# Transformer layer: attention, then a gated feed-forward by seven-product block multiplication

A Trainium2 kernel in raw Bass, and a series of changes to it. Each change is traced through the code, then its result is given.

`schedule()` lists every piece of work in `plan`, and each engine program walks that list and issues only its own steps, so plan order is queue order on every engine. Matrix products with the weights run as `product3`, three matmuls over operands that are split into a high part and a low part in float32r. After attention, step `e` forms seven combinations of the transposed activations per batch: batch 0 stays in `whole`, while batch 1 goes through `eb`, `eh` and `el` to the DRAM tensor `b_d` by `bst` and returns by `bload`. The gate and up products use these seven-fold combinations, and `down` makes 56 visits of 8 per block, fed by `hin`, `hsp`, `tload`, `tadd` and `tsp`. Buffers share addresses over time, and semaphores with cumulative counts, waited on through `Line.wait_ge`, order every hand-over between engines and DMAs.

## The inputs

The reference program's inputs, by name, type and shape:

~~~text
L0_attn_x: float32 [2, 1024, 1024]
L0_attn_attn_qkvw: float32 [1024, 3072]
L0_attn_attn_qkvb: float32 [3072]
L0_attn_attn_ow: float32 [1024, 1024]
L0_attn_attn_ob: float32 [1024]
L0_ffn_W_gate: float32 [2752, 1024]
L0_ffn_W_up: float32 [2752, 1024]
L0_ffn_W_down: float32 [1024, 2752]
~~~

## The kernel

This version passes the check below. Parts that the changes do not touch are left out, as marked.

~~~python
import concourse.bass as bass
from concourse import mybir
from contextlib import ExitStack
B, S, H, HEADS, HD, F = 2, 1024, 1024, 32, 32, 2752
P = 128
KT = H // P
TT = S // P
NF = (F + P - 1) // P
FL = F - (NF - 1) * P
GH = 8
NG = HEADS // GH
ALL = B * HEADS
VW = 66
NPU = 5
LAG = 3
LEAD = 48
PACE = 3
AHEAD = 11
EPS = 1e-5
SCALE = HD ** -0.5
POOL_PL = (1, 4, 7, 10, 13)
NU = NF - 1
CH = NF // 2
DP = TT // 2 * B
AHEAD_G = 5
RING = 7
NW = 3 * NG
FIRST = [(0,), (1,), (2, 3), (4, 5), (6, 7)]
PARTS = [[(0, 0)], [(1, 1), (0, 1), (0, 0)], [(1, 1), (0, 1)], [(0, 1), (0, 0)], [(1, 1), (0, 1), (0, 0), (1, 0)], [(1, 0)], [(1, 1)]]
TAKEN = [0, 2, 4, 6, 8, 10, 11, 11, 11]
PLACE = [(0, 1, 2, 3, 4, 5, 6), (1, 2, 4)]
WHOLE = (0, 3, 5, 6)
def schedule():
    steps, made, later, clock = [], {}, [], [0]
    def step(*s):
        steps.append(s)
        made[s] = clock[0]
    def defer(units, *s):
        later.append([units, s])
    follow = {}
    def due():
        clock[0] += 1
        for d in later:
            d[0] -= 1
        for d in [d for d in later if d[0] <= 0]:
            later.remove(d)
            step(*d[1])
            for units, s in follow.get(d[1][0], lambda *a: ())(*d[1][1:]):
                defer(units, *s)
    def until(*s):
        while s not in made:
            due()
# ... lines 53 to 69 left out
    def paired(n, i):
        for m in (2 * i, 2 * i + 1):
            for g in range(2):
                step("tr", n, m, g)
        step("e", n, i)
    def transposed(n, t):
        for g in range(2):
            step("tr", n, t, g)
            step("trh", n, t, g)
            step("trl", n, t, g)
    def norm(i):
        step("norm", i)
        for t in FIRST[i]:
            if t + 4 < TT:
                step("xload", t + 4)
    loads = [0]
    def loaded(i):
        while loads[0] <= min(i, B * NW - 1):
            n = loads[0]
            if n:
                until("wlo", n - 1, 3)
            step("wload", n)
            for q in range(4):
                defer(5 + (4 if n > 2 else 1) * q, "whi", n, q)
            loads[0] += 1
    groups = []
    def bank(rest=1):
        while len(groups) >= 2 and clock[0] < made.get(groups[-2], clock[0]) + rest:
            yield None
    def past(g):
        while g >= 2 and ("ctx", GH * (g - 1) - 1, TT - 1, 1) not in made:
            yield None
    def v_group(g):
        loaded(3 * g + 1)
        until("wlo", 3 * g, 3)
        yield from past(g)
        for t in range(TT):
            yield from v_tile(g, t)
        loaded(3 * g + 2)
    def v_tile(g, t):
        yield from bank()
        for k in range(KT):
            step("v", g, t, k)
            if k == KT - 1:
                groups.append(("vl", g, t))
                defer(2, "vh", g, t)
            yield 1.5
# ... lines 117 to 149 left out
    def turned(t):
        while ("nready", 1, t) not in made:
            yield None
        for g in range(2):
            yield from bank(2)
            step("tr", 1, t, g)
            groups.append(("trl", 1, t, g))
            defer(1, "trh", 1, t, g)
            yield 2
        if t + 5 < TT:
            defer(2, "nload", 1, t + 5)
    def second_batch():
        defer(5, "nload", 1, 4)
        yield from turned(2)
        loaded(NW + 1)
        yield from past(NG)
        for t in range(TT):
            yield from v_tile(NG, t)
            if t + 3 < TT:
                yield from turned(t + 3)
        loaded(NW + 2)
        yield from qk_chunk(KT, 0)
        yield from qk_chunk(KT, 1)
# ... lines 173 to 226 left out
    def background():
        for b in range(B):
            if b:
                yield from second_batch()
            for c in range(1, KT):
                if c % 2 == 0:
                    yield from v_group(NG * b + c // 2)
                yield from qk_chunk(KT * b + c, 0)
                yield from qk_chunk(KT * b + c, 1)
        yield from project(0)
    def run(steps_of):
        for _ in steps_of:
            due()
    def load_stack(j):
        if j < ALL:
            while ("qk", j // 4, 1, 1, KT - 1) not in made:
                more()
            for what in range(2):
                for half in range(2):
                    until("qkst", j // 4, what, half)
            step("stack", j)
    def scores(j, t, half):
        step("a", j, t, half)
        if t == TT - 1 and half == 1:
            step("mm", j)
            defer(2, "mrow", j)
# ... lines 253 to 282 left out
    def target(s):
        for (s0, w0), (s1, w1) in zip(marks, marks[1:]):
            if s <= s1:
                return w0 + (w1 - w0) * (s - s0) / (s1 - s0)
        return 1e9
    bg, spent = background(), 0
    def more():
        nonlocal spent
        w = next(bg)
        if w is None:
            due()
        else:
            spent += w
        return w
    def fill(s):
        nonlocal spent
        most = spent + 6
        while spent < min(target(s) + 4, most):
            w = next(bg, None)
            if w is None:
                break
            spent += w
# ... lines 305 to 315 left out
    def context(j, t, half):
        if t == 0 and half == 0:
            while ("v", j // GH, TT - 1, KT - 1) not in made:
                more()
            until("vl", j // GH, TT - 1)
        step("ctx", j, t, half)
        if t == TT - 1:
            step("u", j, half)
            if half == 1:
                defer(2, "ust", j)
                if j % 4 == 3:
                    sums.append(j // 4)
    def inverse(c):
        until("ust", 4 * c + 3)
        step("zin", c)
        defer(6 if c < B * KT - 1 else 4, "zinv", c)
# ... lines 332 to 379 left out
def products(u):
    return 3 if u % NF == NU else 7
def operands(u):
    return 2 if u % NF == NU else 7
def feed_forward(step):
# ... lines 385 to 387 left out
    follow = {}
    def then(u, q, *steps):
        follow.setdefault((u, q), []).extend(steps)
    for m in range(3, 7):
# ... lines 392 to 400 left out
        then(*at_, ("bload", PLACE[1][m]))
        then(*hi, ("bhi", 1, m))
        then(*lo, ("blo", 1, m))
    for q, at_ in ((0, (NU, 0)), (3, (NU, 1)), (5, (NU, 2)), (6, (NU, 2))):
        then(*at_, ("bload", q))
    late = B * NF
    for v in range(2):
        then(late - 5, 2 * v, ("hin", v))
        then(late - 4, 2 * v, ("hsp", v))
    then(late - 1, 0, ("hin", 2))
    then(late - 1, 2, ("hsp", 2))
    for f, at_ in enumerate([(late - 2, 1)] * 4 + [(late - 2, 2)] * 4 + [(late - 2, 4)] * 3):
        then(*at_, ("tload", f))
    for f, at_ in enumerate([(late - 2, q) for q in (3, 3, 4, 4, 5, 5, 6, 6)] + [(late - 1, 0), (late - 1, 0), (late - 1, 1)]):
        then(*at_, ("tsp", f))
    ready = []
    for i, (u, q) in enumerate(order):
        want = needs[min(i + AHEAD_G, len(order) - 1)]
        for v in (want[0] - 1, want[0]):
            for r in range(operands(v) if v >= 0 else 0):
# ... lines 421 to 446 left out
            else:
                step(*s)
    for s in ready:
        step("mul", *s)
    step("hs", hidden // 2 - 1)
    step("ast", hidden // 2 - 1)
    down(step)
def down(step):
    visits = 7 * DP
    for v in range(visits):
        q, j = divmod(v, DP)
        if 2 < v + 2 < visits:
            step("hsp", v + 2)
        if q < 6:
            for f in range(TAKEN[j], TAKEN[j + 1]):
                step("tload", CH * (q + 1) + f)
                if len(PARTS[q + 1]) > 1:
                    step("tadd", CH * (q + 1) + f)
            for f in range(TAKEN[j - 2], TAKEN[j - 1]) if j > 1 else ():
                step("tsp", CH * (q + 1) + f)
        for block in {2: "x", 4: "zu", 5: "y"}.get(q, ""):
            step("yin", block, j)
            step("yadd", block, j)
        step("y", v)
        if q == 4 and j:
            step("out", "z", j - 1)
        if q == 5:
            step("out", *("yx"[0], j - 1) if j else ("z", DP - 1))
            if j > 1:
                step("out", "x", j - 2)
        if q == 6:
            step("out", *[("x", DP - 2), ("x", DP - 1)][j] if j < 2 else ("u", j - 2))
            if j == 0:
                step("out", "y", DP - 1)
        if v + 3 < visits:
            step("hin", v + 3)
    for j in range(DP - 2, DP):
        step("out", "u", j)
def of_v(g, t):
    return g * TT + t + 1
def of_qk(c, what, half):
    return (c * 2 + what) * 2 + half + 1
def of_tile(j, t, half):
    return (j * TT + t) * 2 + half + 1
def of_split(i):
    return 4 * (i + 1)
def of_part(c, half):
    return 2 * c + half + 1
def of_tr(n, t, g):
    return (n * TT + t) * 2 + g + 1
def of_norm(n, t):
    return n * TT + t + 1
def of_rstd(n, i=0):
    return i + 1 if n == 0 else len(FIRST) + n
def of_o(n, half):
    return 2 * n + half + 1
def of_product(u, q):
    return u // NF * (7 * NU + 3) + u % NF * 7 + q + 1
def of_operand(u, q):
    return u // NF * (7 * NU + 2) + u % NF * 7 + q + 1
def of_sum(u, n):
    return u // NF * (7 * NU + 2) + u % NF * 7 + n + 1
def of_weights(u, n):
    return u // NF * 4 * NU + u % NF * 4 + n + 1
def of_hidden(u, half):
    return 2 * u + (half if u % NF < NU else 1 - half) + 1
def of_block(b, m):
    return 2 * (7 * b + m + 1)
def of_block_of(b, q):
    return of_block(b, PLACE[b].index(q))
def of_down(q, j, n=0):
    return (0, 0, DP, 2 * DP, 4 * DP, 5 * DP, 6 * DP)[q] + (2 * j + n if q == 3 else j) + 1
def of_combined(m):
    q, f = divmod(m, CH)
    return sum(CH * (len(p) - 1) for p in PARTS[:q]) + (f + 1) * (len(PARTS[q]) - 1)
def of_y_part(block, j):
    return {"x": j, "z": DP + 2 * j, "u": DP + 2 * j + 1, "y": 3 * DP + j}[block] + 1
def of_pair_hi(n, i):
    return 4 * (i + 1) if n == 2 else 16 + 6 * (i + 1)
def of_pair(n, i):
    return 4 * (i + 1) if n == 2 else 16 + 8 * (i + 1)
def on_pool(n):
    return n % 16 in POOL_PL and n // 16 < ALL - 1
def pool_lows(n):
    heads = min(n // 16, ALL - 1)
    return heads * len(POOL_PL) + (sum(m < n % 16 for m in POOL_PL) if heads < ALL - 1 else 0)
class Line:
    def __init__(self, engine, sems):
        self.engine, self.sems, self.passed = engine, sems, {}
    def wait_ge(self, name, n):
        if n > self.passed.get(name, 0):
            self.passed[name] = n
            self.engine.wait_ge(self.sems[name], n)
SEMS = ["d_const", "d_w", "g_wh", "v_wl", "p_tr", "a_xh", "v_xl", "v_st", "v_var", "a_sd", "v_rq", "v_n", "d_s", "v_ss",
        "p_v", "a_vh", "v_vl", "p_qk", "a_qh", "v_ql", "d_stg0", "d_stg1", "d_st0", "d_st1", "d_st2",
        "p_a", "v_mx", "v_mm", "p_m", "v_mh", "v_ml", "d_m0", "d_m1", "p_st", "a_p", "a_ph", "g_pl", "v_pl", "p_pv",
        "a_u", "d_u0", "d_u1", "d_z0", "d_z1", "v_r", "d_r0", "d_r1", "d_c0", "d_c1", "g_cs", "a_ch", "v_cl", "d_cs",
        "d_o0", "d_o1", "a_oh", "v_ol", "d_bo", "d_ct0", "d_ct1", "d_ct2", "d_xr0", "d_xr1", "d_xr2", "g_xr", "p_o", "v_o", "v_os",
        "d_ys0", "d_ys1", "d_ys2", "a_e", "v_e", "d_bs", "a_bh", "v_bl", "d_g0", "d_g1", "g_s", "a_gh", "v_gl",
        "p_g", "a_x", "v_po", "a_sl", "v_h", "g_hs", "v_ms", "g_t", "a_th", "v_tl", "a_sh", "v_sl", "a_dx", "v_dp", "g_y", "d_out", "p_y", "v_one"] + [f"d_x{t}" for t in range(4)] + [f"d_t{i}" for i in range(CH)] + [f"d_a{q}" for q in range(7)]
SEMS += [f"d_b{q}" for q in range(7)] + [f"d_h{i}" for i in range(3)] + [f"d_yi{i}" for i in range(4)] + [f"d_n{t}" for t in range(TT)]
def program(nc, x, wqkv, bqkv, wo, bo, wgu, wt, wd, ident, out):
    f32, f32r = mybir.dt.float32, mybir.dt.float32r
    ALU, ACT, AX = mybir.AluOpType, mybir.ActivationFunctionType, mybir.AxisListType
    ctx = ExitStack()
    with ctx:
        s = {name: ctx.enter_context(nc.semaphore(name)) for name in SEMS}
        ps = [ctx.enter_context(nc.psum_tensor(f"ps{i}", [P, 512], f32)) for i in range(8)]
        def sb(name, shape, dt=f32):
            return ctx.enter_context(nc.sbuf_tensor(name, shape, dt))
# ... lines 557 to 569 left out
        def at(name, kb, shape, dt=f32, start=None):
            return nc.alloc_sbuf_tensor_at(name, shape, dt, offset=(zone if start is None else start) + int(1024 * kb))
# ... lines 572 to 587 left out
        ln_n = [at(f"ln_n{i}", (40, 44, 120, 124)[i], [P, H]) for i in range(4)]
        ln_s = at("ln_s", 135, [P, H])
        turn = {1: [at(f"turn1_{t}", (145, 149, 141, 40, 44)[t % 5], [P, H]) for t in range(TT)],
                2: [at(f"turn2_{t}", 64 + 4 * (t % 2), [P, H]) for t in range(TT)],
                3: [at(f"turn3_{t}", 64 + 4 * (t % 2), [P, H]) for t in range(TT)]}
        ct = [at(f"ct{i}", (0, 8, 24)[i], [P, 2, KT, P], f32r) for i in range(3)]
        xr = [at(f"xr{i}", (145, 149, 44)[i], [P, H]) for i in range(3)]
        oraw = [at(f"oraw{i}", (32, 16)[i], [P, KT, 256]) for i in range(2)]
        bo_b = at("bo_b", 141, [P, H])
        eb = [at(f"eb{q}", 48 + 2 * q, [P, 4, P]) for q in range(7)]
        eh = [at(f"eh{i}", kb, [P, 4, P], f32r) for i, kb in enumerate((62, 128, 130, 132))]
        el = [at(f"el{i}", 48 + 2 * q, [P, 4, P], f32r) for i, q in enumerate(WHOLE)]
        bq = [(72, None), (88, None), (104, None)] + [(16 * i, base) for i in range(4)]
        bh = [at(f"bh{q}", kb, [P, 4, 512], f32r, start) for q, (kb, start) in enumerate(bq)]
        bl = [at(f"bl{q}", kb + 8, [P, 4, 512], f32r, start) for q, (kb, start) in enumerate(bq)]
        braw = [at(f"braw{q}", kb + 8, [P, 4, 512], f32, start) for q, (kb, start) in enumerate(bq)]
        whole = [at(f"whole{q}", kb, [P, 4, 512]) for q, kb in enumerate((80, 96, 112, 120, 128, 48, 56))]
        graw = [at(f"graw{i}", 16 + 8 * i, [P, 2, KT, P]) for i in range(2)]
        gh = [at(f"gh{i}", (32, 36, 40, 8, 12, 0, 4)[i], [P, 4, P], f32r) for i in range(RING)]
# ... lines 607 to 623 left out
        def internal(name, shape):
            return nc.dram_tensor(name, shape, f32, kind="Internal").ap()
# ... lines 626 to 634 left out
        plan = schedule()
        def halves(half):
            return slice(512 * half, 512 * half + 512)
        def tile_of(t):
            return slice(P * t, P * t + P)
        def tile_at(m):
            return 4 * (m % 2) + m // 2
        def tr_bank(n, t, g):
            return ps[4 * (n - 2) + 2 * (t % 2) + g]
        def last_use(u, q):
            return of_product(u, q if u % NF < NU else q + 1)
        split_order = [(u, q) for u in range(B * NF) for q in range(operands(u))]
        def ring_free(n):
            return last_use(*split_order[n - RING]) if n >= RING else 0
        def bank_read(n):
            b, r = divmod(n, 7 * NU + 3)
            u, q = b * NF + min(r // 7, NU), r - 7 * min(r // 7, NU)
            if q == 0:
                return "a_x", u + 1
            return "v_po", of_sum(u, q - 1 if q < 3 or u % NF == NU else q)
        def gu_operand(u, q):
            raw, (s0, s1) = graw[u % 2], gs[u % 2]
            if u % NF == NU:
                return raw[:, 0, 4 * q:4 * q + 4, :]
            return (raw[:, 0, 0:4, :], s1[:, :, :], raw[:, 1, 0:4, :], s0[:, :, :], raw[:, 1, 4:8, :], raw[:, 0, 4:8, :], s1[:, :, :])[q]
        def block_raw(b, m):
            return (braw if b else whole)[PLACE[b][m]]
        def parts_of(n, i):
            return [eb[q][:, :, :] if n == 3 else whole[q][:, :, tile_of(i)] for q in range(7)]
        def block_free(b, q):
            return of_product(NF * b - 2, q) if q in (1, 2, 4) else of_product(NF * b - 1, {0: 0, 3: 1, 6: 1, 5: 2}[q])
        def slice_free(m):
            u = B * NF - 1
            return of_product(u - 1, (1, 1, 1, 1, 2, 2, 2, 2, 4, 4, 4)[m]) if m < CH else of_product(u, 2)
        def slice_loads(m):
            return sum(len(PARTS[q]) for q in range(m // CH + 1))
        def slice_temps(m):
            return tt[(m - CH) % 3]
        def down_read(v):
            q, j = divmod(v, DP)
            return ("v_dp", of_down(q, j, 1)) if q else ("a_dx", j + 1)
        def pe_program(e):
            pe = Line(e, s)
            freed, groups = {}, 0
            a_free, scored = [("v_mx", 0), ("v_mx", 0)], 0
            def product3(dst, ah, al, bh, bl, k, last):
                e.matmul(dst, ah, bh, start=(k == 0), stop=False)
                e.matmul(dst, al, bh, start=False, stop=False)
                return e.matmul(dst, ah, bl, start=False, stop=last)
            for what, *at_ in plan:
                if what == "tr":
# ... lines 686 to 697 left out
                    else:
                        bk, src = tr_bank(n, t, g), turn[n][t]
                        if t >= 2:
                            pe.wait_ge("a_e", of_pair_hi(n, t // 2 - 1))
                            pe.wait_ge("v_e", of_pair(n, t // 2 - 1))
                        elif n == 2:
                            pe.wait_ge("a_ph", of_tile(ALL - 1, TT - 1, 1))
# ... lines 705 to 795 left out
                elif what == "g":
# ... lines 797 to 801 left out
                    else:
                        pe.wait_ge("a_e", of_pair_hi(2, 3))
                        pe.wait_ge("v_e", of_pair(2, 3))
                    if u % NF < NU:
                        terms = [(q, q)]
                    else:
                        terms = [[(0, 0)], [(0, 3), (1, 6)], [(1, 5)]][q]
                    for i, (w, x_) in enumerate(terms):
                        r = of_operand(u, w)
                        pe.wait_ge("v_gl", r)
                        if b and x_ in WHOLE:
                            pe.wait_ge(f"d_b{x_}", 32)
                        else:
                            pe.wait_ge("v_bl", of_block_of(b, x_))
                        sl = (r - 1) % RING
                        for k in range(4):
                            m = product3(bk[:, :], gh[sl][:, k, :], gl[sl][:, k, :], bh[x_][:, k, :], bl[x_][:, k, :], 4 * i + k,
                                         4 * i + k == 4 * len(terms) - 1)
                    m.then_inc(s["p_g"], 1)
                elif what == "y":
                    v, = at_
                    q, j = divmod(v, DP)
                    bk = ps[(v + 4) % 8]
                    if v >= 8:
                        pe.wait_ge(*down_read(v - 8))
                    elif v >= 4:
                        for n in range(1, 5):
                            pe.wait_ge(*bank_read(of_product(B * NF - 1, 2) - n))
                    else:
                        pe.wait_ge("a_e", of_pair_hi(3, 3))
                        pe.wait_ge("v_e", of_pair(3, 3))
                    pe.wait_ge("v_sl", v + 1)
                    for f in range(CH):
                        m = CH * q + f
                        pe.wait_ge("v_tl", m + 1)
                        a, z = m % (2 * CH), v % 3
                        i = product3(bk[:, :], sh[z][:, f, :], sl_[z][:, f, :], th[a][:, :], tl[a][:, :], f, f == CH - 1)
                    i.then_inc(s["p_y"], 1)
        def act_program(e):
            act = Line(e, s)
            for what, *at_ in plan:
# ... lines 843 to 851 left out
                elif what == "trh":
# ... lines 853 to 859 left out
                    act.wait_ge("p_tr", of_tr(n, t, g))
                    e.activation(xh[:, 4 * g:4 * g + 4, tile_of(t)], bk[:, :].rearrange("p (k c) -> p k c", k=4), ACT.Copy).then_inc(s["a_xh"], 1)
                elif what == "vh":
                    g, t = at_
# ... lines 864 to 870 left out
                elif what == "qh":
# ... lines 872 to 878 left out
                    bias = bqkv_c[:, KT * kind + c % KT:KT * kind + c % KT + 1]
                    e.activation(stg[sl][:, 0, :], ps[6 + bank_of["qk", c, kind, half]][:, :], ACT.Identity, bias=bias).then_inc(s["a_qh"], 1)
                elif what == "ones":
                    act.wait_ge("v_n", of_norm(0, TT - 1))
# ... lines 883 to 890 left out
                elif what == "u":
                    j, half = at_
                    act.wait_ge("p_pv", of_tile(j, TT - 1, half))
                    act.wait_ge(f"d_u{j % 2}", 48 * (j // 2))
                    e.activation(uu[j % 2][:, halves(half)], ps[4 + half][0:65, :], ACT.Copy).then_inc(s["a_u"], 1)
                elif what == "ch":
                    c, half = at_
# ... lines 898 to 902 left out
                elif what == "ohi":
                    i, n = at_
                    k, z = slice(2 * n, 2 * n + 2), slice(256 * i, 256 * i + 256)
                    act.wait_ge(f"d_o{i % 2}", 16 * (i // 2 + 1))
                    act.wait_ge("p_qk", of_qk(B * KT - 1, 1, i // 2))
                    act.wait_ge("p_v", of_v(B * NG - 1, TT - 1))
                    e.activation(xh[:, k, z], oraw[i % 2][:, k, :], ACT.Copy).then_inc(s["a_oh"], 1)
                elif what == "e":
                    n, i = at_
                    part = parts_of(n, i)
                    if n == 3:
                        act.wait_ge("v_bl", of_block(0, 6))
                        act.wait_ge("d_bs", 176 * i)
                    moves = ((0, 0, 0), (5, 0, 1), (2, 1, 0), (6, 1, 1))
                    for q, m, g in moves:
                        act.wait_ge("p_tr", of_tr(n, 2 * i + m, g))
                        src = tr_bank(n, m, g)[:, :].rearrange("p (k c) -> p k c", k=4)
                        to = eh[WHOLE.index(q)][:, :, :] if n == 3 and q in (5, 6) else part[q]
                        e.activation(to, src, ACT.Copy).then_inc(s["a_e"], 1)
                    if n == 3:
                        for k, q in enumerate((0, 3)):
                            act.wait_ge("v_e", of_pair(n, i) - 7)
                            e.activation(eh[k][:, :, :], part[q], ACT.Copy).then_inc(s["a_e"], 1)
                elif what == "bhi":
                    b, m = at_
                    q = PLACE[b][m]
                    if b:
                        act.wait_ge(f"d_b{q}", 16)
                        act.wait_ge("p_g", block_free(b, q))
                    else:
                        act.wait_ge("v_e", of_pair(2, 3))
                        act.wait_ge("p_o", of_o(B * TT - 1, 1) if q >= 3 else 0)
                    for i in range(2):
                        z = slice(2 * i, 2 * i + 2)
                        e.activation(bh[q][:, z, :], block_raw(b, m)[:, z, :], ACT.Copy).then_inc(s["a_bh"], 1)
                elif what == "gsp":
                    u, q = at_
                    n = of_operand(u, q) - 1
                    act.wait_ge(f"d_g{u % 2}", 16 * (u // 2 + 1))
                    if u % NF < NU and q in (1, 2, 3, 6):
                        act.wait_ge("g_s", of_weights(u, {1: 2, 2: 1, 3: 0, 6: 3}[q]))
                    act.wait_ge("p_g", ring_free(n))
                    if n < RING:
                        act.wait_ge("p_o", of_o(B * TT - (3, 1)[n > 4], 1))
                    e.activation(gh[n % RING][:, :, :], gu_operand(u, q), ACT.Copy).then_inc(s["a_gh"], 1)
                elif what == "g":
                    u, q = at_
                    if q == 0:
                        act.wait_ge("p_g", of_product(u, q))
                        act.wait_ge("v_h", of_hidden(u - 1, 0) if u else 0)
                        if u == 0:
                            act.wait_ge("d_ys2", 16 * 5)
                            act.wait_ge("v_os", B * TT - 1)
                        e.activation(gx[:, :], ps[(of_product(u, q) - 1) % 4][:, :], ACT.Copy).then_inc(s["a_x"], 1)
                elif what == "silu":
                    u, half = at_
                    if u % NF < NU:
                        src = (gx, gu)[half]
                        act.wait_ge("v_po", of_sum(u, 5 + half))
                        e.activation(src[:, :], src[:, :], ACT.Silu).then_inc(s["a_sl"], 1)
                    else:
                        act.wait_ge("v_po", of_sum(u, 1 - half))
                        act.wait_ge("v_ms", 2 * (u // NF + 1))
                        e.activation((gy, gz)[half][u % 2][P - FL:P, :], (gx, gu)[half][0:P - FL, :], ACT.Silu).then_inc(s["a_sl"], 1)
                elif what == "hsp":
                    v, = at_
                    act.wait_ge(f"d_h{v % 3}", 16 * (v // 3 + 1))
                    e.activation(sh[v % 3][:, :, :], sraw[v % 3][:, :, :], ACT.Copy).then_inc(s["a_sh"], 1)
                elif what == "tsp":
                    m, = at_
                    a = m % (2 * CH)
                    act.wait_ge(f"d_t{m % CH}", 16 * slice_loads(m))
                    if len(PARTS[m // CH]) > 1:
                        act.wait_ge("g_t", of_combined(m))
                    e.activation(th[a][:, :], traw[a][:, :], ACT.Copy).then_inc(s["a_th"], 1)
                elif what == "y":
                    v, = at_
                    if v < DP:
                        act.wait_ge("p_y", v + 1)
                        act.wait_ge("v_bl", of_block(1, 2))
                        e.activation(blocks["x"][v][:, :], ps[(v + 4) % 8][:, :], ACT.Copy).then_inc(s["a_dx"], 1)
        def dve_program(e):
            dve = Line(e, s)
# ... lines 986 to 1001 left out
            for what, *at_ in plan:
                if what == "norm":
                    i, = at_
                    tiles = FIRST[i]
                    for t in tiles:
                        dve.wait_ge(f"d_x{t % 4}", 16 * (t // 4 + 1))
                        for h in range(2):
                            e.bn_stats(st6[:, t, 6 * h:6 * h + 6], ln_x[t % 4][:, halves(h)]).then_inc(s["v_st"], 1)
# ... lines 1010 to 1119 left out
                elif what == "osum":
                    n, half = at_
                    z = halves(half)
                    dve.wait_ge("p_o", of_o(n, half))
                    dve.wait_ge("g_xr", n + 1)
                    e.tensor_tensor(xr[n % 3][:, z], ps[6 + bank_of["o", n, half]][:, :], xr[n % 3][:, z], ALU.add).then_inc(s["v_o"], 1)
                elif what == "e":
                    n, i = at_
                    first, copied = of_pair(n, i - 1) if i else 16 * (n - 2), of_pair_hi(n, i - 1) if i else 16 * (n - 2)
                    part = parts_of(n, i)
                    b12, b21, b22 = (tr_bank(n, m, g)[:, :].rearrange("p (k c) -> p k c", k=4) for m, g in ((1, 0), (0, 1), (1, 1)))
                    dve.wait_ge("d_bs", 176 * i if n == 3 else 0)
                    dve.wait_ge("p_tr", of_tr(n, 2 * i + 1, 1))
                    dve.wait_ge("a_e", copied + 3)
                    e.tensor_tensor(part[3], b12, part[0], ALU.subtract).then_inc(s["v_e"], 1)
                    dve.wait_ge("a_e", copied + 4)
                    e.tensor_tensor(part[2], b22, part[2], ALU.subtract).then_inc(s["v_e"], 1)
                    dve.wait_ge("v_e", first + 1)
                    e.tensor_tensor(part[1], b22, part[3], ALU.subtract).then_inc(s["v_e"], 1)
                    dve.wait_ge("v_e", first + 3)
                    e.scalar_tensor_tensor(part[4], b21, -1.0, part[1], ALU.mult, ALU.add).then_inc(s["v_e"], 1)
                    if n == 3:
                        e.tensor_tensor(el[2][:, :, :], b21, eh[2][:, :, :], ALU.subtract).then_inc(s["v_e"], 1)
                        e.tensor_tensor(el[3][:, :, :], b22, eh[3][:, :, :], ALU.subtract).then_inc(s["v_e"], 1)
                        for k, q in enumerate((0, 3)):
                            dve.wait_ge("a_e", copied + 5 + k)
                            e.tensor_tensor(el[k][:, :, :], part[q], eh[k][:, :, :], ALU.subtract).then_inc(s["v_e"], 1)
                elif what == "blo":
                    b, m = at_
                    q = PLACE[b][m]
                    for i in range(2):
                        z = slice(2 * i, 2 * i + 2)
                        dve.wait_ge("a_bh", of_block(b, m) - 1 + i)
                        e.tensor_tensor(bl[q][:, z, :], block_raw(b, m)[:, z, :], bh[q][:, z, :], ALU.subtract).then_inc(s["v_bl"], 1)
                elif what == "gsp":
                    u, q = at_
# ... lines 1156 to 1158 left out
                elif what == "g":
# ... lines 1160 to 1163 left out
                    bk = ps[(n - 1) % 4]
                    dve.wait_ge("p_g", n)
                    if u % NF == NU:
                        dve.wait_ge("a_x", u + 1)
# ... lines 1168 to 1243 left out
        def pool_program(e):
            pool = Line(e, s)
            for what, *at_ in plan:
# ... lines 1247 to 1277 left out
                elif what == "gs":
                    u, = at_
                    if u % NF < NU:
                        (a11, a12), (a21, a22) = ([graw[u % 2][:, kind, 4 * k:4 * k + 4, :] for k in range(2)] for kind in range(2))
                        s0, s1 = (gs[u % 2][n][:, :, :] for n in range(2))
                        pool.wait_ge(f"d_g{u % 2}", 16 * (u // 2 + 1))
                        if u >= 2:
                            pool.wait_ge("v_gl", of_operand(u - 2, operands(u - 2) - 1))
                        elif u:
                            pool.wait_ge("g_xr", B * TT)
                        else:
                            pool.wait_ge("d_cs", 32 * of_part(B * KT - 1, 1))
                        e.tensor_tensor(s0, a21, a22, ALU.add).then_inc(s["g_s"], 1)
                        pool.wait_ge("g_s", of_weights(u, 0))
                        e.tensor_tensor(a21, a11, a21, ALU.subtract).then_inc(s["g_s"], 1)
                        e.tensor_tensor(s1, s0, a11, ALU.subtract).then_inc(s["g_s"], 1)
                        pool.wait_ge("g_s", of_weights(u, 2))
                        pool.wait_ge("v_gl", of_operand(u, 1))
                        e.tensor_tensor(s1, a12, s1, ALU.subtract).then_inc(s["g_s"], 1)
                elif what == "hs":
# ... lines 1298 to 1300 left out
                    for half in range(2):
                        pool.wait_ge("v_h", of_hidden(2 * g + 1, half))
                    pool.wait_ge("v_ms", 2 * (g // CH + (g % CH == CH - 1)))
                    if g == 0:
                        pool.wait_ge("v_bl", of_block(0, 6))
                    for q in (3, 2, 1, 6):
                        pool.wait_ge(f"d_a{q}", 16 * g)
                    e.tensor_tensor(s1, z0, z1, ALU.add).then_inc(s["g_hs"], 1)
                    e.tensor_tensor(s3, y0, z0, ALU.subtract).then_inc(s["g_hs"], 1)
                    pool.wait_ge("g_hs", 4 * g + 1)
                    e.tensor_tensor(s2, s1, y0, ALU.subtract).then_inc(s["g_hs"], 1)
                    pool.wait_ge("g_hs", 4 * g + 3)
                    e.tensor_tensor(s4, y1, s2, ALU.subtract).then_inc(s["g_hs"], 1)
                elif what == "tadd":
                    m, = at_
                    q, a = m // CH, m % (2 * CH)
                    pool.wait_ge(f"d_t{m % CH}", 16 * slice_loads(m))
                    done = of_combined(m - 1)
                    for n in range(1, len(PARTS[q])):
                        if n > 1:
                            pool.wait_ge("g_t", done + n - 1)
                        op = ALU.add if n == 2 else ALU.subtract
                        e.tensor_tensor(traw[a][:, :], traw[a][:, :], slice_temps(m)[n - 1][:, :], op).then_inc(s["g_t"], 1)
                elif what == "yadd":
                    block, j = at_
                    n = of_y_part(block, j) - 1
                    pool.wait_ge(f"d_yi{n % 4}", 16 * (n // 4 + 1))
                    pool.wait_ge("v_dp", of_down(*{"x": (1, j), "z": (3, j), "u": (3, j, 1), "y": (4, j)}[block]))
                    to = blocks[block][j]
                    e.tensor_tensor(to[:, :], to[:, :], yb[n % 4][:, :], ALU.add).then_inc(s["g_y"], 1)
        def sp_program(e):
            sp = Line(e, s)
            def copy(dst, src, name):
                dst, src = (a.bitcast(f32) if a.dtype == f32r else a for a in (dst, src))
                e.dma_start(dst, src).then_inc(s[name], 16)
            for what, *at_ in plan:
                if what == "xload":
# ... lines 1338 to 1476 left out
                elif what == "ystore":
                    n, = at_
                    b, t = divmod(n, TT)
                    sp.wait_ge("v_o", of_o(n, 1))
                    copy(y_d[b, tile_of(t), :], xr[n % 3][:, :], f"d_ys{n % 3}")
                elif what == "bst":
                    n, i = at_
                    sp.wait_ge("a_e", of_pair_hi(n, i))
                    sp.wait_ge("v_e", of_pair(n, i))
                    for q in PLACE[1]:
                        copy(b_d[:, q, :, tile_of(i)], eb[q][:, :, :], "d_bs")
                    for k, q in enumerate(WHOLE):
                        copy(b_d[:, q, :, tile_of(i)], el[k][:, :, :], "d_bs")
                        copy(b_d[:, 7 + k, :, tile_of(i)], eh[k][:, :, :], "d_bs")
                elif what == "bload":
                    q, = at_
                    sp.wait_ge("d_bs", 176 * 4)
                    sp.wait_ge("p_g", block_free(1, q))
                    copy((bl if q in WHOLE else braw)[q][:, :, :], b_d[:, q, :, :], f"d_b{q}")
                    if q in WHOLE:
                        copy(bh[q][:, :, :], b_d[:, 7 + WHOLE.index(q), :, :], f"d_b{q}")
                elif what == "gin":
                    u, = at_
                    if u >= 2:
                        sp.wait_ge("v_gl", of_operand(u - 2, operands(u - 2) - 1))
                    elif u:
                        sp.wait_ge("p_o", of_o(B * TT - 2, 1))
                    else:
# ... lines 1505 to 1509 left out
                elif what == "ast":
                    g, = at_
                    b, f = divmod(g, CH)
                    for half in range(2):
                        sp.wait_ge("v_h", of_hidden(2 * g + 1, half))
                    sp.wait_ge("v_ms", 2 * (b + (f == CH - 1)))
                    for q, src in ((0, gy[0]), (5, gy[1]), (4, gz[1])):
                        copy(a_d[b, q, :, f, :], src[:, :], f"d_a{q}")
                    for q, n in ((3, 0), (2, 1), (1, 2), (6, 3)):
                        sp.wait_ge("g_hs", 4 * g + n + 1)
                        copy(a_d[b, q, :, f, :], hs[n][:, :], f"d_a{q}")
                elif what == "hin":
                    v, = at_
                    q, j = divmod(v, DP)
                    b, i = divmod(j, TT // 2)
                    sp.wait_ge(f"d_a{q}", 16 * CH * (b + 1))
                    if v >= 3:
                        sp.wait_ge("p_y", v - 2)
                    elif v == 2:
                        sp.wait_ge("p_g", of_product(B * NF - 1, 0))
                    else:
                        sp.wait_ge("d_bs", 176 * 4)
                    copy(sraw[v % 3][:, :, :], a_d[b, q, :, :, tile_of(i)], f"d_h{v % 3}")
                elif what == "tload":
                    m, = at_
                    q, f = divmod(m, CH)
                    a = m % (2 * CH)
                    if q >= 2:
                        sp.wait_ge("p_y", DP * (q - 1))
                    else:
                        sp.wait_ge("p_g", slice_free(m))
                    if len(PARTS[q]) > 1:
                        sp.wait_ge("g_t", of_combined(m - 3))
                        for i in (3, 2, 1, 6, 4, 5, 0):
                            sp.wait_ge(f"d_a{i}", 16 * CH * B)
                    for n, (fh, nh) in enumerate(PARTS[q]):
                        to = slice_temps(m)[n - 1] if n else traw[a]
                        copy(to[:, :], wd[tile_of(f + CH * fh), halves(nh)], f"d_t{m % CH}")
                elif what == "yin":
                    block, j = at_
                    n = of_y_part(block, j) - 1
                    (b, i), (t, nh) = divmod(j, TT // 2), {"x": (0, 0), "u": (0, 1), "y": (4, 0), "z": (4, 1)}[block]
                    sp.wait_ge("g_y", n - 3 if n >= 4 else 0)
                    copy(yb[n % 4][:, :], y_d[b, tile_of(i + t), halves(nh)], f"d_yi{n % 4}")
                elif what == "out":
                    block, j = at_
                    (b, i), (t, nh) = divmod(j, TT // 2), {"x": (0, 0), "u": (0, 1), "y": (4, 0), "z": (4, 1)}[block]
                    if block in "zy":
                        sp.wait_ge("g_y", of_y_part(block, j))
                    else:
                        sp.wait_ge("v_dp", of_down({"x": 5, "u": 6}[block], j))
                    copy(out[b, tile_of(i + t), halves(nh)], blocks[block][j][:, :], "d_out")
            sp.wait_ge("d_out", 16 * 4 * DP)
        bank_of = {}
        taken = {"bg": 0, "a": 0}
# ... lines 1565 to 1581 left out
def kernel(L0_attn_x, L0_attn_attn_qkvw, L0_attn_attn_qkvb, L0_attn_attn_ow, L0_attn_attn_ob,
# ... lines 1583 to 1589 left out
    def rows_first(w):
        return c(w.reshape(-1, P, KT, P).transpose(0, 3, 2, 1))
# ... lines 1592 to 1603 left out
    args = [nc.dram_tensor(f"in_{n}", a.shape, mybir.dt.from_np(a.dtype), kind="ExternalInput").ap() for n, a in arrays.items()]
    args.append(nc.dram_tensor("out_0", (B, S, H), mybir.dt.float32, kind="ExternalOutput").ap())
# ... lines 1606 to 1609 left out
~~~

## The check

Each version is built for the chip and then run in the instruction-level simulator with its race detector on. The run must end, and the outputs must be finite and agree with the reference within bounds. A version can fail by a data race (a PSUM bank conflict among them), a semaphore race, a deadlock, NaN or inf, wrong values, a read of memory that it has not written, or a refusal by the build. The simulator fills memory that was never written with NaN and refuses most reads of bytes that still belong to an earlier tile.

## Change 1, to the kernel above

~~~diff
--- before.py
+++ after.py
@@ -407,8 +407,6 @@
     for v in range(2):
         then(late - 5, 2 * v, ("hin", v))
         then(late - 4, 2 * v, ("hsp", v))
-    then(late - 1, 0, ("hin", 2))
-    then(late - 1, 2, ("hsp", 2))
     for f, at_ in enumerate([(late - 2, 1)] * 4 + [(late - 2, 2)] * 4 + [(late - 2, 4)] * 3):
         then(*at_, ("tload", f))
     for f, at_ in enumerate([(late - 2, q) for q in (3, 3, 4, 4, 5, 5, 6, 6)] + [(late - 1, 0), (late - 1, 0), (late - 1, 1)]):
@@ -453,16 +451,17 @@
     down(step)
 def down(step):
     visits = 7 * DP
+    step("hin", 2)
     for v in range(visits):
         q, j = divmod(v, DP)
-        if 2 < v + 2 < visits:
+        if v + 2 < visits:
             step("hsp", v + 2)
         if q < 6:
             for f in range(TAKEN[j], TAKEN[j + 1]):
                 step("tload", CH * (q + 1) + f)
                 if len(PARTS[q + 1]) > 1:
                     step("tadd", CH * (q + 1) + f)
-            for f in range(TAKEN[j - 2], TAKEN[j - 1]) if j > 1 else ():
+            for f in range(TAKEN[j - 1], TAKEN[j]) if j else ():
                 step("tsp", CH * (q + 1) + f)
         for block in {2: "x", 4: "zu", 5: "y"}.get(q, ""):
             step("yin", block, j)
@@ -543,7 +542,7 @@
         "a_u", "d_u0", "d_u1", "d_z0", "d_z1", "v_r", "d_r0", "d_r1", "d_c0", "d_c1", "g_cs", "a_ch", "v_cl", "d_cs",
         "d_o0", "d_o1", "a_oh", "v_ol", "d_bo", "d_ct0", "d_ct1", "d_ct2", "d_xr0", "d_xr1", "d_xr2", "g_xr", "p_o", "v_o", "v_os",
         "d_ys0", "d_ys1", "d_ys2", "a_e", "v_e", "d_bs", "a_bh", "v_bl", "d_g0", "d_g1", "g_s", "a_gh", "v_gl",
-        "p_g", "a_x", "v_po", "a_sl", "v_h", "g_hs", "v_ms", "g_t", "a_th", "v_tl", "a_sh", "v_sl", "a_dx", "v_dp", "g_y", "d_out", "p_y", "v_one"] + [f"d_x{t}" for t in range(4)] + [f"d_t{i}" for i in range(CH)] + [f"d_a{q}" for q in range(7)]
+        "p_g", "a_x", "v_po", "a_sl", "v_h", "g_hs", "v_ms", "g_t", "a_th", "v_tl", "a_sh", "v_sl", "a_dx", "v_dp", "g_y", "d_out", "p_y", "v_one"] + [f"d_x{t}" for t in range(4)] + [f"d_t{i}" for i in range(2 * CH)] + [f"d_a{q}" for q in range(7)]
 SEMS += [f"d_b{q}" for q in range(7)] + [f"d_h{i}" for i in range(3)] + [f"d_yi{i}" for i in range(4)] + [f"d_n{t}" for t in range(TT)]
 def program(nc, x, wqkv, bqkv, wo, bo, wgu, wt, wd, ident, out):
     f32, f32r = mybir.dt.float32, mybir.dt.float32r
@@ -667,7 +666,7 @@
             u = B * NF - 1
             return of_product(u - 1, (1, 1, 1, 1, 2, 2, 2, 2, 4, 4, 4)[m]) if m < CH else of_product(u, 2)
         def slice_loads(m):
-            return sum(len(PARTS[q]) for q in range(m // CH + 1))
+            return sum(len(PARTS[q]) for q in range(m // CH % 2, m // CH + 1, 2))
         def slice_temps(m):
             return tt[(m - CH) % 3]
         def down_read(v):
@@ -971,7 +970,7 @@
                 elif what == "tsp":
                     m, = at_
                     a = m % (2 * CH)
-                    act.wait_ge(f"d_t{m % CH}", 16 * slice_loads(m))
+                    act.wait_ge(f"d_t{a}", 16 * slice_loads(m))
                     if len(PARTS[m // CH]) > 1:
                         act.wait_ge("g_t", of_combined(m))
                     e.activation(th[a][:, :], traw[a][:, :], ACT.Copy).then_inc(s["a_th"], 1)
@@ -1314,7 +1313,7 @@
                 elif what == "tadd":
                     m, = at_
                     q, a = m // CH, m % (2 * CH)
-                    pool.wait_ge(f"d_t{m % CH}", 16 * slice_loads(m))
+                    pool.wait_ge(f"d_t{a}", 16 * slice_loads(m))
                     done = of_combined(m - 1)
                     for n in range(1, len(PARTS[q])):
                         if n > 1:
@@ -1544,7 +1543,7 @@
                             sp.wait_ge(f"d_a{i}", 16 * CH * B)
                     for n, (fh, nh) in enumerate(PARTS[q]):
                         to = slice_temps(m)[n - 1] if n else traw[a]
-                        copy(to[:, :], wd[tile_of(f + CH * fh), halves(nh)], f"d_t{m % CH}")
+                        copy(to[:, :], wd[tile_of(f + CH * fh), halves(nh)], f"d_t{a}")
                 elif what == "yin":
                     block, j = at_
                     n = of_y_part(block, j) - 1
~~~

The change queues `("hin", 2)` and `("hsp", 2)` from `down`, runs each `tsp` there one visit sooner after its `tload`, and gives every `traw` slot its own `d_t` semaphore. Two things are to be checked: whether `slice_loads` equals the copies counted on `d_t{a}` when slice `m` has landed, and whether the new plan order leaves no engine waiting on work queued behind it.

Slot `a = m % (2 * CH)` serves blocks of one parity only, and `tload` issues `len(PARTS[q])` copies of 16 each on `d_t{a}`. Slots 0 to 10 receive 1, 2, 4 and 1 copies for q = 0, 2, 4, 6, so the full counts are 16, 48, 112 and 128. Slots 11 to 21 receive 3, 2 and 1, giving 48, 80 and 96. The stepped range in `slice_loads` sums exactly these, and from q = 2 a refill waits `p_y` at `DP * (q - 1)`, past the products that used the slot. The counts agree.

SP meets `("hin", 2)` after the last `ast`. It waits `d_a0` at 176, which eleven `ast` steps supply, and `p_g` at 298 of 300 products. In the plan ScalarE's `("hsp", 2)` stands behind it, in visit 0, and product 2 is queued two visits later. A `tsp` in visit j takes slices whose `tload` and `tadd` stand in visit j - 1, and slice 10 is taken at j = 6, before the next block. `hin` for v + 3 waits `p_y` at v + 1, behind product v. Each of these waits points to an earlier step.

Verdict: it passes the check.

Result: the version passed the check.

## Change 2, on top of change 1

This one passes the check and is taken as given; a later change starts from it.

~~~diff
--- before.py
+++ after.py
@@ -407,6 +407,8 @@
     for v in range(2):
         then(late - 5, 2 * v, ("hin", v))
         then(late - 4, 2 * v, ("hsp", v))
+    then(late - 1, 0, ("hin", 2))
+    then(late - 1, 2, ("hsp", 2))
     for f, at_ in enumerate([(late - 2, 1)] * 4 + [(late - 2, 2)] * 4 + [(late - 2, 4)] * 3):
         then(*at_, ("tload", f))
     for f, at_ in enumerate([(late - 2, q) for q in (3, 3, 4, 4, 5, 5, 6, 6)] + [(late - 1, 0), (late - 1, 0), (late - 1, 1)]):
@@ -451,17 +453,16 @@
     down(step)
 def down(step):
     visits = 7 * DP
-    step("hin", 2)
     for v in range(visits):
         q, j = divmod(v, DP)
-        if v + 2 < visits:
+        if 2 < v + 2 < visits:
             step("hsp", v + 2)
         if q < 6:
             for f in range(TAKEN[j], TAKEN[j + 1]):
                 step("tload", CH * (q + 1) + f)
                 if len(PARTS[q + 1]) > 1:
                     step("tadd", CH * (q + 1) + f)
-            for f in range(TAKEN[j - 1], TAKEN[j]) if j else ():
+            for f in range(TAKEN[j - 2], TAKEN[j - 1]) if j > 1 else ():
                 step("tsp", CH * (q + 1) + f)
         for block in {2: "x", 4: "zu", 5: "y"}.get(q, ""):
             step("yin", block, j)
@@ -911,7 +912,7 @@
                     part = parts_of(n, i)
                     if n == 3:
                         act.wait_ge("v_bl", of_block(0, 6))
-                        act.wait_ge("d_bs", 176 * i)
+                        act.wait_ge("d_bs", 80 * i)
                     moves = ((0, 0, 0), (5, 0, 1), (2, 1, 0), (6, 1, 1))
                     for q, m, g in moves:
                         act.wait_ge("p_tr", of_tr(n, 2 * i + m, g))
~~~

## Change 3, on top of change 2

~~~diff
--- before.py
+++ after.py
@@ -594,7 +594,7 @@
         xr = [at(f"xr{i}", (145, 149, 44)[i], [P, H]) for i in range(3)]
         oraw = [at(f"oraw{i}", (32, 16)[i], [P, KT, 256]) for i in range(2)]
         bo_b = at("bo_b", 141, [P, H])
-        eb = [at(f"eb{q}", 48 + 2 * q, [P, 4, P]) for q in range(7)]
+        eb = at("eb", 48, [P, 7, 4, P])
         eh = [at(f"eh{i}", kb, [P, 4, P], f32r) for i, kb in enumerate((62, 128, 130, 132))]
         el = [at(f"el{i}", 48 + 2 * q, [P, 4, P], f32r) for i, q in enumerate(WHOLE)]
         bq = [(72, None), (88, None), (104, None)] + [(16 * i, base) for i in range(4)]
@@ -660,7 +660,7 @@
         def block_raw(b, m):
             return (braw if b else whole)[PLACE[b][m]]
         def parts_of(n, i):
-            return [eb[q][:, :, :] if n == 3 else whole[q][:, :, tile_of(i)] for q in range(7)]
+            return [eb[:, q, :, :] if n == 3 else whole[q][:, :, tile_of(i)] for q in range(7)]
         def block_free(b, q):
             return of_product(NF * b - 2, q) if q in (1, 2, 4) else of_product(NF * b - 1, {0: 0, 3: 1, 6: 1, 5: 2}[q])
         def slice_free(m):
@@ -1128,7 +1128,7 @@
                     first, copied = of_pair(n, i - 1) if i else 16 * (n - 2), of_pair_hi(n, i - 1) if i else 16 * (n - 2)
                     part = parts_of(n, i)
                     b12, b21, b22 = (tr_bank(n, m, g)[:, :].rearrange("p (k c) -> p k c", k=4) for m, g in ((1, 0), (0, 1), (1, 1)))
-                    dve.wait_ge("d_bs", 176 * i if n == 3 else 0)
+                    dve.wait_ge("d_bs", 80 * i if n == 3 else 0)
                     dve.wait_ge("p_tr", of_tr(n, 2 * i + 1, 1))
                     dve.wait_ge("a_e", copied + 3)
                     e.tensor_tensor(part[3], b12, part[0], ALU.subtract).then_inc(s["v_e"], 1)
@@ -1483,16 +1483,14 @@
                     n, i = at_
                     sp.wait_ge("a_e", of_pair_hi(n, i))
                     sp.wait_ge("v_e", of_pair(n, i))
-                    for q in PLACE[1]:
-                        copy(b_d[:, q, :, tile_of(i)], eb[q][:, :, :], "d_bs")
-                    for k, q in enumerate(WHOLE):
-                        copy(b_d[:, q, :, tile_of(i)], el[k][:, :, :], "d_bs")
+                    copy(b_d[:, 0:7, :, tile_of(i)], eb[:, :, :, :], "d_bs")
+                    for k in range(4):
                         copy(b_d[:, 7 + k, :, tile_of(i)], eh[k][:, :, :], "d_bs")
                 elif what == "bload":
                     q, = at_
-                    sp.wait_ge("d_bs", 176 * 4)
+                    sp.wait_ge("d_bs", 80 * 4)
                     sp.wait_ge("p_g", block_free(1, q))
-                    copy((bl if q in WHOLE else braw)[q][:, :, :], b_d[:, q, :, :], f"d_b{q}")
+                    copy(braw[q][:, :, :], b_d[:, q, :, :], f"d_b{q}")
                     if q in WHOLE:
                         copy(bh[q][:, :, :], b_d[:, 7 + WHOLE.index(q), :, :], f"d_b{q}")
                 elif what == "gin":
@@ -1528,7 +1526,7 @@
                     elif v == 2:
                         sp.wait_ge("p_g", of_product(B * NF - 1, 0))
                     else:
-                        sp.wait_ge("d_bs", 176 * 4)
+                        sp.wait_ge("d_bs", 80 * 4)
                     copy(sraw[v % 3][:, :, :], a_d[b, q, :, :, tile_of(i)], f"d_h{v % 3}")
                 elif what == "tload":
                     m, = at_
~~~

The change makes `eb` one tensor, stores it with a single copy per `bst`, loads every block through `braw`, and sets the remaining `d_bs` waits to multiples of 80. Two things are to be checked: whether each `el[k]` occupies the slice of `eb` that the single copy stores as its block, and whether every `d_bs` wait matches the copies that `bst` now issues.

`eb` begins at 48 KiB and holds seven blocks of 2 KiB, so block q lies at 48 + 2q. `el` for `WHOLE` = (0, 3, 5, 6) lies at 48, 54, 58 and 60, exactly blocks 0, 3, 5 and 6. In step `e` VectorE reads `part[0]`, which is `eb[:, 0, :, :]`, and writes the remainder through `el[0]` over those bytes. It does likewise for `el[1]`, and fills `el[2]` and `el[3]` from PSUM. The places match, but four blocks of `eb` now belong to the `el` tensors.

`bst` issues one copy of `eb` and four of `eh`, 5 * 16 = 80, and the waits are `80 * i` or `80 * 4`. The counts match.

The first `bst`, for i = 0, waits `v_e` at 24, after all eight VectorE writes. Its copy then reads `eb[:, :, :, :]`, and block 0 belongs to `el0`, so the read is refused. A chip would store the right bytes. `bload` through `braw` leaves `bl[0]` under the same fault, but it waits for four stores and comes later.

Verdict: it reads memory that it has not written, or goes out of bounds.

Result: the version read memory that it had not written, or went out of bounds.

~~~text
RuntimeError: Attempt to read data for sbuf tensor eb_133 (id: 102) accessed memory that's potentially conflicting with
  - el0_138 (line 571, 
~~~

## Change 4, to the kernel above

~~~diff
--- before.py
+++ after.py
@@ -821,14 +821,14 @@
                 elif what == "y":
                     v, = at_
                     q, j = divmod(v, DP)
-                    bk = ps[(v + 4) % 8]
+                    bk = ps[v % 8]
                     if v >= 8:
                         pe.wait_ge(*down_read(v - 8))
-                    elif v >= 4:
+                    elif v < 4:
                         for n in range(1, 5):
                             pe.wait_ge(*bank_read(of_product(B * NF - 1, 2) - n))
                     else:
-                        pe.wait_ge("a_e", of_pair_hi(3, 3))
+                        pe.wait_ge("a_e", of_pair(3, 3))
                         pe.wait_ge("v_e", of_pair(3, 3))
                     pe.wait_ge("v_sl", v + 1)
                     for f in range(CH):
@@ -912,17 +912,11 @@
                     part = parts_of(n, i)
                     if n == 3:
                         act.wait_ge("v_bl", of_block(0, 6))
-                        act.wait_ge("d_bs", 176 * i)
-                    moves = ((0, 0, 0), (5, 0, 1), (2, 1, 0), (6, 1, 1))
-                    for q, m, g in moves:
+                        act.wait_ge("d_bs", 16 * i)
+                    for q, m, g in ((0, 0, 0), (5, 0, 1), (2, 1, 0), (6, 1, 1)):
                         act.wait_ge("p_tr", of_tr(n, 2 * i + m, g))
                         src = tr_bank(n, m, g)[:, :].rearrange("p (k c) -> p k c", k=4)
-                        to = eh[WHOLE.index(q)][:, :, :] if n == 3 and q in (5, 6) else part[q]
-                        e.activation(to, src, ACT.Copy).then_inc(s["a_e"], 1)
-                    if n == 3:
-                        for k, q in enumerate((0, 3)):
-                            act.wait_ge("v_e", of_pair(n, i) - 7)
-                            e.activation(eh[k][:, :, :], part[q], ACT.Copy).then_inc(s["a_e"], 1)
+                        e.activation(part[q], src, ACT.Copy).then_inc(s["a_e"], 1)
                 elif what == "bhi":
                     b, m = at_
                     q = PLACE[b][m]
~~~

The change moves the matmuls of step `y` to `ps[v % 8]` with rearranged waits, and reduces ScalarE's step `e` to four copies into `part` behind a `d_bs` wait of `16 * i`. Two things are to be checked: whether `a_e` reaches every count that `of_pair_hi` and `of_pair` ask of it, and whether the readers of step `y` use the bank that its matmuls write.

Step `e` with n = 2 brings `a_e` to 16, and each n = 3 step now adds four. After i = 0 it stands at 20, while `of_pair_hi(3, 0)` asks 22, as does the transpose of tile 2. ScalarE's next copies wait for that transpose, so the circle is closed; `of_pair(3, 3)` asks 48. The `16 * i` wait also covers one of eleven `bst` copies.

The matmuls of step `y` write `ps[v % 8]`, yet ScalarE's `y` still reads `ps[(v + 4) % 8]`, bank 4 for product 0. That fault lies in `down`, far later.

VectorE at i = 0 first needs 19 and 20 on `a_e`, which the four copies supply. After its four `part` writes it subtracts `eh[2]` from `b21`, ahead of its wait for 21, so this precedes the deadlock. The copies for q = 5 and 6 now go to `eb`, so `eh[2]` was never filled. Its bytes, 130 to 132 KiB, lie inside `whole[4]` at 128 to 136, written by VectorE for n = 2. The read is refused, and a chip would subtract stale values.

Verdict: it reads memory that it has not written, or goes out of bounds.

Result: the version read memory that it had not written, or went out of bounds.

~~~text
RuntimeError: Attempt to read data for sbuf tensor eh2_142 (id: 111) accessed memory that's potentially conflicting with
  - whole4_173 (line 571, 
~~~
